# A change to a kernel

A Trainium2 kernel in raw Bass. Each change is traced through the code before it is run; then its result is given, and at the end why.

## The inputs

From the reference program:

~~~python
kernel_name = 'mk_lm_tower_d1_tok_ids1024_r4_347945'
~~~

The reference program's inputs, by name, type and shape:

~~~text
x: int32 [64, 256]
L0_tok_embed_table: float32 [32768, 256]
L0_attn_Wf: float32 [256, 256]
L0_attn_Wi: float32 [256, 256]
L0_attn_Wh: float32 [256, 256]
L0_ffn_fast_b: float32 [16, 16]
L0_ffn_w_fc: float32 [1024, 256]
L0_ffn_w_proj: float32 [256, 1024]
L0_ffn_u: float32 [1024, 16]
L0_ffn_v: float32 [16, 256]
L0_ffn_gate: float32 []
~~~

## The kernel

This version passes the check below. Parts that the changes do not touch are left out, as marked.

~~~python
from contextlib import ExitStack
import concourse.bass as bass
from concourse import mybir
ALU = mybir.AluOpType
ACT = mybir.ActivationFunctionType
AX = mybir.AxisListType.X
F32 = mybir.dt.float32
F16 = mybir.dt.float16
BF16 = mybir.dt.bfloat16
I32 = mybir.dt.int32
P = 128
SEQS, T = 64, 256
D = 256
V = 32768
HID = 1024
R = 16
CHUNK = 512
N = SEQS * T // CHUNK
TILES = CHUNK // P
KD = D // P
FC = HID // P
EPS = 1e-5
FMAX = 3.4028234663852886e38
# ... lines 24 to 27 left out
FIRST_LOOP, LAST_LOOP = 3, N - 4
def build(nc, ids, table, wf, wi, wh, fast_b, w_fc, w_proj, u, v, gate, out):
    ctx = ExitStack()
    with ctx:
        def sb(name, shape, dt=F32):
            return ctx.enter_context(nc.sbuf_tensor(name, shape, dt))
        def sem(name):
            return ctx.enter_context(nc.semaphore(name))
        ident = sb("ident", [P, P])
        w_hi = sb("w_hi", [P, KD, 6, P], F16)
        w_lo = sb("w_lo", [P, KD, 6, P], F16)
        w_back = sb("w_back", [P, 6])
        fc_t = sb("fc_t", [P, KD, HID], BF16)
        low_a = sb("low_a", [P, KD, P], F16)
        low_u = sb("low_u", [P, HID], F16)
        relu_scale = sb("relu_scale", [P, FC])
        proj_t = sb("proj_t", [P, FC, D], BF16)
        proj_scale = sb("proj_scale", [P, D])
        minus_half = sb("minus_half", [P, TILES])
# ... lines 47 to 54 stand in the diff
        moments = [sb(f"moments{k}", [P, TILES, 2]) for k in range(2)]
# ... lines 56 to 63 stand in the diff
        cand_lin = sb("cand_lin", [P, KD, CHUNK])
        cand = sb("cand", [P, KD, CHUNK])
        value = sb("value", [P, KD, CHUNK])
        hid = sb("hid", [P, KD, CHUNK])
        low = sb("low", [P, CHUNK], F16)
        relu = sb("relu", [P, 2, 2, CHUNK])
        sq = sb("sq", [P, 2, 2, CHUNK])
        sq_hi = sb("sq_hi", [P, FC, CHUNK], F16)
        sq_lo = sb("sq_lo", [P, FC, CHUNK], F16)
        y_sb = sb("y_sb", [P, TILES, D])
        out_sb = sb("out_sb", [P, 2, TILES, D])
        ids_sb = sb("ids_sb", [P, P], I32)
        ids_f = sb("ids_f", [P, 4, P])
        w_raw = sb("w_raw", [P, 6, D])
# ... lines 78 to 80 left out
        fc_raw = sb("fc_raw", [P, FC, D])
        fc_a = sb("fc_a", [P, FC, D])
        fc_b = sb("fc_b", [P, FC, D], BF16)
# ... lines 84 to 93 left out
        u_hi = sb("u_hi", [P, FC, R], F16)
# ... lines 95 to 107 left out
        v_sb = sb("v_sb", [R, D])
        fb_sb = sb("fb_sb", [R, R])
        fb_t = sb("fb_t", [R, R])
        a_sb = sb("a_sb", [R, D])
        a_sq = sb("a_sq", [R, D])
        a_ss = sb("a_ss", [R, 1])
        a_norm = sb("a_norm", [R, 1])
        a_pow = sb("a_pow", [R, 1], I32)
        a_inv = sb("a_inv", [R, 1])
        a_nb = sb("a_nb", [R, P])
        plus_half = sb("plus_half", [R, 1])
        ones = sb("ones", [P, P])
        a_hi = sb("a_hi", [P, KD, R], F16)
        turned = ctx.enter_context(nc.psum_tensor("turned", [P, 1024], F32))
        y_ps = ctx.enter_context(nc.psum_tensor("y_ps", [P, TILES, D], F32))
# ... lines 123 to 129 stand in the diff
        ids_in, w_in, fc_in, pj_in, low_in = (sem(x) for x in ("ids_in", "w_in", "fc_in", "pj_in", "low_in"))
        blank_ready, ident_ready, consts_ready = sem("blank_ready"), sem("ident_ready"), sem("consts_ready")
        dve_chain = sem("dve_chain")
        ids_turned, idx_ready, ids_masked = sem("ids_turned"), sem("idx_ready"), sem("ids_masked")
        w_scaled, w_turned, w_hi_ready, w_lo_ready = (sem(x) for x in ("w_scaled", "w_turned", "w_hi_ready", "w_lo_ready"))
        fb_turned, fb_ready, a_ready, a_copied, a_summed, a_rooted, a_scaled, a_turned, low_a_ready = (sem(x) for x in (
            "fb_turned", "fb_ready", "a_ready", "a_copied", "a_summed", "a_rooted", "a_scaled", "a_turned", "low_a_ready"))
        anorm_spread, bound_set, bound_spread, u_ready, u_turned, u_copied = (sem(x) for x in (
            "anorm_spread", "bound_set", "bound_spread", "u_ready", "u_turned", "u_copied"))
        abs_summed, u_scaled, diag_ready, scales_set = (sem(x) for x in (
# ... lines 140 to 159 stand in the diff
        value_ready = sem("value_ready")
        scanned = sem("scanned")
        hid_turned = sem("hid_turned")
        h1_ready = sem("h1_ready")
        low_done = sem("low_done")
        low_hi_ready = sem("low_hi_ready")
        low_ready = sem("low_ready")
        fc_done = sem("fc_done")
        relu_ready = sem("relu_ready")
        sq_ready = sem("sq_ready")
        sq_hi_ready = sem("sq_hi_ready")
        sq_lo_ready = sem("sq_lo_ready")
# ... lines 172 to 175 left out
        def wait(eng, s, count):
            if not isinstance(count, int) or count > 0:
                eng.wait_ge(s, count)
        def pass_on(eng, passed, n):
            if not isinstance(n, int):
                eng.sem_inc(passed, 1)
        def steps(eng, step):
            for n in range(FIRST_LOOP):
                step(n, n // 2, n % 2)
            with eng.Fori(0, (LAST_LOOP + 1 - FIRST_LOOP) // 2) as i:
                step(i * 2 + FIRST_LOOP, i + FIRST_LOOP // 2, FIRST_LOOP % 2)
                step(i * 2 + FIRST_LOOP + 1, i + (FIRST_LOOP + 1) // 2, (FIRST_LOOP + 1) % 2)
            for n in range(LAST_LOOP + 1, N + 1):
# ... lines 189 to 194 stand in the diff
            sp.dma_start(ids_sb[:, :], ids.rearrange("b (h p) -> (b h) p", p=P)).then_inc(ids_in, 16)
            for g, w in enumerate((wf, wi, wh)):
                sp.dma_start(w_raw[:, 2 * g:2 * g + 2, :], w.rearrange("(h p) d -> p h d", p=P)).then_inc(w_in, 16)
            sp.dma_start(v_sb[:, :], v[:, :]).then_inc(low_in, 16)
            sp.dma_start(fb_sb[:, :], fast_b[:, :]).then_inc(low_in, 16)
            sp.dma_start(gate_sb[:, :], gate.partition_broadcast(P)).then_inc(low_in, 16)
# ... lines 201 to 207 stand in the diff
                first = sp.snap(m * CHUNK) if not isinstance(m, int) else m * CHUNK
                sp.wait_ge(out_ready, m + 1)
                sp.dma_start(out[bass.ds(first, CHUNK), :].rearrange("(j p) d -> p j d", p=P),
                             out_sb[:, even, :, :]).then_inc(stored[even], 16)
            steps(sp, step)
            for s in stored:
                sp.wait_ge(s, 16 * (N // 2))
        @block.gpsimd
        def _(pool):
            pool.memset(ident[:, :], 0.0).then_inc(blank_ready, 1)
            pool.memset(minus_half[:, :], -0.5).then_inc(consts_ready, 1)
            pool.memset(plus_half[:, :], 0.5).then_inc(consts_ready, 1)
            pool.memset(ones[:, :], 1.0).then_inc(consts_ready, 1)
            pool.wait_ge(blank_ready, 1)
# ... lines 222 to 228 stand in the diff
                pool.tensor_copy(idx_now[:, par, :], idx_all[:, bass.ds(c * TILES, TILES)]).then_inc(idx_set, 1)
                pool.wait_ge(raw_cleared, c + 1)
                pool.wait_ge(idx_set, c + 1)
                pass_on(pool, pool_passed, c)
                for j in range(TILES):
                    pool.indirect_dma_start(
                        rows_raw[:, par, j, :], None, table,
                        bass.IndirectOffsetOnAxis(ap=idx_now[:, par, j:j + 1], axis=0),
                        bounds_check=V - 1, oob_is_err=False).then_inc(gathered[par], 16)
            def root(k, c):
                pool.wait_ge(moments_ready[k], TILES * (c + 1))
                pass_on(pool, pool_passed, c)
                pool.tensor_scalar(var_eps[k][:, :], moments[k][:, :, 1], EPS, None, ALU.add)\
# ... lines 242 to 254 left out
            def step(n, h, par):
                m = n - 1
                first = isinstance(n, int) and n == 1
                if known_below(n, N - 1) and not first:
                    root(0, n + 1)
                if isinstance(n, int) and n == 0:
# ... lines 261 to 264 left out
                if known_below(n, N):
                    for e in range(KD):
                        pool.wait_ge(cand_ready, 2 * n + e + 1)
                        wait(pool, scanned, 4 * (n - 1) + 2 * e + 2)
# ... lines 269 to 271 left out
                if isinstance(n, int) and n == 0:
                    root(1, n)
                    pool.wait_ge(u_scaled, 1)
                    pool.tensor_tensor(u_diag[:, :, :], ident[:, :].unsqueeze(1).to_broadcast([P, FC, P]),
                                       u_inv[:, :].unsqueeze(2).to_broadcast([P, FC, P]), ALU.mult)\
                        .then_inc(diag_ready, 1)
                if first:
                    root(0, n + 1)
                if known_below(n, N - 3) and not (isinstance(n, int) and n == 0):
                    clear(n + 3, 1 - par)
                    gather(n + 3, 1 - par)
                if not isinstance(n, int) or 0 < n < N:
                    root(1, n)
                if not isinstance(n, int) or n > 0:
                    wait(pool, stored[1 - par], (h if par else h - 1) * 16)
                    pool.wait_ge(h1_ready, m + 1)
                    pool.wait_ge(y_scaled, m + 1)
                    pool.tensor_tensor(out_sb[:, 1 - par, :, :], y_sb[:, :, :], h1[:, 1 - par, :, :], ALU.add)\
                        .then_inc(out_ready, 1)
            steps(pool, step)
        @block.scalar
        def _(act):
            act.wait_ge(fc_in, 16)
            for g in range(FC):
                act.activation(fc_a[:, g, :], fc_raw[:, g, :], ACT.Abs, accum_out=fc_s[:, 0, g:g + 1])\
                    .then_inc(abs_summed, 1)
            for b in range(3):
                act.wait_ge(w_turned, b + 1)
                act.activation(w_hi[:, :, :, :].rearrange("p k g e -> p (k g e)")[:, b * 512:(b + 1) * 512],
                               bank[b][:, :], ACT.Copy).then_inc(w_hi_ready, 1)
            act.wait_ge(pj_in, 16)
            for k in range(KD):
# ... lines 304 to 311 stand in the diff
                wait(act, fc_done, FC * m)
                act.activation(low[:, :], bank[0][:, :], ACT.Copy).then_inc(low_hi_ready, 1)
            def copy_fc(b):
                k, g = divmod(4 * b, FC)
                act.wait_ge(fc_turned, b + 1)
                act.activation(fc_t[:, k, g * P:(g + 4) * P], fc_area[b], ACT.Copy).then_inc(fc_copied, 1)
            def copy_proj(b):
                act.wait_ge(pj_turned, b + 1)
                act.activation(proj_t[:, 2 * b:2 * b + 2, :], y_ps[:, 2 * (b % 2):2 * (b % 2) + 2, :], ACT.Copy)\
                    .then_inc(pj_copied, 1)
            def step(n, h, par):
# ... lines 323 to 333 stand in the diff
                                (forget, ACT.Sigmoid, 0.0), (inp, ACT.Sigmoid, 0.0),
                                (cand_sig, ACT.Sigmoid, 0.0), (cand_lin, ACT.Identity, 0.5))):
                            g = min(q, 2)
                            act.wait_ge(gate_done, 6 * n + 3 * e + g + 1)
                            if q == 0:
                                wait(act, scanned, 4 * (n - 1) + 2 * e + 2)
                            if q == 1:
                                wait(act, value_ready, 2 * (n - 1) + e + 1)
                            if q >= 2:
# ... lines 343 to 350 stand in the diff
                            if isinstance(n, int) and (n, e, q) == (0, 0, 1):
                                act.wait_ge(a_ready, 1)
# ... lines 353 to 359 stand in the diff
                                    copy_fc(b)
                elif back:
                    low_high(m)
                if isinstance(n, int) and n == 1:
                    for b in range(2, 4):
                        copy_fc(b)
                    for b in range(2):
                        act.wait_ge(u_turned, b + 1)
                        act.activation(low_u[:, b * 512:(b + 1) * 512], y_half[b], ACT.Copy)\
                            .then_inc(u_copied, 1)
                for p in range(FC // 2):
                    if back:
                        for f in (2 * p, 2 * p + 1):
                            act.wait_ge(fc_done, FC * m + f + 1)
                            wait(act, sq_ready, 4 * m + p - 1)
                            act.activation(relu[:, p % 2, f % 2, :], bank[fc_bank[f]][:, :], ACT.Relu,
                                           scale=relu_scale[:, f:f + 1]).then_inc(relu_ready, 1)
                        act.wait_ge(relu_ready, FC * m + 2 * p + 2)
# ... lines 378 to 389 stand in the diff
            pe.wait_ge(ident_ready, 1)
            pe.wait_ge(ids_masked, 1)
            pe.transpose(y_ps[:, 0, 0:P], ids_f[:, 3, :], ident[:, :]).then_inc(ids_turned, 1)
            pe.wait_ge(w_scaled, 1)
            for b in range(3):
                for q in range(4):
                    k, g = divmod(4 * b + q, 6)
                    ins = pe.transpose(bank[b][:, q * P:(q + 1) * P], w_raw[:, g, k * P:(k + 1) * P], ident[:, :])
                ins.then_inc(w_turned, 1)
            def low_rank_product(p):
                if p == 0:
                    pe.wait_ge(low_in, 64)
                    pe.transpose(y_ps[0:R, 2, 32:32 + R], fb_sb[:, :], ident[0:R, 0:R]).then_inc(fb_turned, 1)
                if p == 1:
                    pe.wait_ge(fb_ready, 1)
                    pe.matmul(y_ps[0:R, 1, :], fb_t[:, :], v_sb[:, :], start=True, stop=True).then_inc(a_ready, 1)
                if p == 5:
                    pe.wait_ge(a_scaled, 2)
                    for k in range(KD):
                        pe.transpose(y_ps[:, 2, 64 + k * R:64 + (k + 1) * R], a_sb[:, k * P:(k + 1) * P],
# ... lines 410 to 423 stand in the diff
            def spread_proj_scale():
                pe.wait_ge(scales_set, KD)
                for k in range(KD):
                    ins = pe.matmul(y_ps[:, 3, k * P:(k + 1) * P], pj_b[:, k, :], ident[:, :], start=True, stop=True)
                ins.then_inc(pj_spread, 1)
            def turn_fc(b):
                if b >= 2:
                    pe.wait_ge(fc_copied, b - 1)
                for q in range(4):
                    k, g = divmod(4 * b + q, FC)
                    ins = pe.matmul(fc_area[b][:, q * P:(q + 1) * P], fc_b[:, g, k * P:(k + 1) * P], u_diag[:, g, :],
                                    start=True, stop=True)
                ins.then_inc(fc_turned, 1)
            def turn_u():
                for b in range(2):
                    pe.wait_ge(u_ready, b + 1)
                    for q in range(4):
                        ins = pe.transpose(y_half[b][:, q * P:(q + 1) * P],
                                           u_parts[:, 4 * b + q, :, :, :, :].rearrange("p a b c r -> p (a b c r)"),
                                           ident[:, :])
                    ins.then_inc(u_turned, 1)
            def turn_proj(b):
                pe.wait_ge(pj_ready, KD)
                if b < 2:
                    pe.wait_ge(u_copied, 2)
                else:
                    pe.wait_ge(pj_copied, b - 1)
                for f in range(2):
                    for k in range(KD):
                        ins = pe.transpose(y_ps[:, 2 * (b % 2) + f, k * P:(k + 1) * P],
# ... lines 454 to 461 stand in the diff
                    pe.wait_ge(gate_taken, 8 * n + 1)
# ... lines 463 to 478 stand in the diff
                            wait(pe, relu_ready, FC * (n - 2) + (6, 7, 8, 5)[p])
                            if isinstance(n, int) and n == 1:
                                pe.wait_ge(gate_taken, 8)
                            if isinstance(n, int) and n == 0:
                                pe.wait_ge(w_lo_ready, 3)
                        else:
                            pe.wait_ge(gate_taken, 8 * n + (2, 4)[p - 4])
# ... lines 486 to 516 stand in the diff
                    for b in range(2, 4):
                        turn_fc(b)
                    turn_u()
                    pe.wait_ge(fc_copied, 4)
                    pe.wait_ge(u_copied, 2)
                    pe.wait_ge(u_ready, 2)
                for f in range(FC):
                    if back:
                        if f == 1:
                            pe.wait_ge(low_ready, m + 1)
                            pe.wait_ge(low_hi_ready, m + 1)
                        elif f > 3:
                            pe.wait_ge(relu_ready, FC * m + f - 3)
                        elif front:
                            pe.wait_ge(gate_taken, 8 * n + (5, 0, 6, 8)[f])
                        else:
# ... lines 533 to 562 stand in the diff
                        pe.wait_ge(pj_copied, 4)
                    for f in range(FC):
                        if f % 2 == 0:
                            pe.wait_ge(sq_hi_ready, 4 * m + f // 2 + 1)
                            pe.wait_ge(sq_lo_ready, 4 * m + f // 2 + 1)
                        for j in range(TILES):
                            for part in (sq_hi, sq_lo):
                                ins = pe.matmul(y_ps[:, j, :], part[:, f, j * P:(j + 1) * P], proj_t[:, f, :],
                                                start=(f == 0 and j % 2 == 0 and part is sq_hi),
                                                stop=(f == FC - 1 and part is sq_lo), skip_group_check=True)
                    ins.then_inc(y_done, 1)
            steps(pe, step)
        @block.vector
        def _(dve):
            chain = [0]
            def mark(ins):
                chain[0] += 1
                return ins.then_inc(dve_chain, 1)
# ... lines 581 to 587 left out
            mark(dve.tensor_tensor(ids_f[:, 0, :], ids_f[:, 0, :], ids_f[:, 1, :], ALU.add))
# ... lines 589 to 593 left out
            mark(dve.scalar_tensor_tensor(ids_f[:, 1, :], ids_f[:, 0, :], -float(V), ids_f[:, 2, :], ALU.add, ALU.mult))
            settle()
            dve.tensor_scalar(ids_f[:, 3, :], ids_f[:, 1, :], float(V), None, ALU.add).then_inc(ids_masked, 1)
# ... lines 597 to 600 left out
            settle()
            mark(dve.tensor_scalar(w_max[:, :], w_max[:, :], 2.0 ** -60, None, ALU.max))
            settle()
            mark(dve.tensor_scalar(w_pow[:, :], w_max[:, :].bitcast(I32), EXPONENT, None, ALU.bitwise_and))
            settle()
            mark(dve.tensor_scalar(w_back[:, :], w_pow[:, :].bitcast(F32), 1 / W_TOP, None, ALU.mult))
            settle()
            mark(dve.reciprocal(w_inv[:, :], w_back[:, :]))
            settle()
            for g in range(6):
                ins = mark(dve.tensor_scalar(w_raw[:, g, :], w_raw[:, g, :], w_inv[:, g:g + 1], None, ALU.mult))
            settle()
            dve.tensor_copy(w_max[:, 0:1], w_inv[:, 0:1]).then_inc(w_scaled, 1)
# ... lines 614 to 626 stand in the diff
                dve.wait_ge(stats_ready[k], TILES * (c + 1))
                pass_on(dve, dve_passed, c)
                for j in range(TILES):
# ... lines 630 to 642 stand in the diff
                mark(dve.tensor_scalar(a_norm[:, :], a_norm[:, :], 2.0 ** -60, None, ALU.max))
                settle()
                mark(dve.tensor_scalar(a_pow[:, :], a_norm[:, :].bitcast(I32), EXPONENT, None, ALU.bitwise_and))
                settle()
                mark(dve.reciprocal(a_inv[:, :], a_pow[:, :].bitcast(F32)))
                settle()
                dve.wait_ge(consts_ready, 3)
                dve.wait_ge(a_copied, 1)
                dve.tensor_scalar(a_sb[:, :], a_sb[:, :], a_inv[:, :], LOW_TOP, ALU.mult, ALU.mult).then_inc(a_scaled, 1)
                dve.tensor_scalar(a_nb[:, :], ones[0:R, :], a_pow[:, :].bitcast(F32), None, ALU.mult).then_inc(a_scaled, 1)
            def split_low_rank():
                dve.wait_ge(a_turned, KD)
                a_cols = y_ps[:, 2, 64:64 + KD * R].rearrange("p (k r) -> p k r", k=KD)
                mark(dve.tensor_copy(a_hi[:, :, :], a_cols))
                settle()
                low_av = low_a[:, :, :].rearrange("p k (s a u r) -> p k s a u r", s=2, a=2, u=2)
                for s in range(2):
                    for q in range(2):
                        mark(dve.tensor_copy(low_av[:, :, s, 0, q, :], a_hi[:, :, :]))
                        mark(dve.tensor_tensor(low_av[:, :, s, 1, q, :], a_cols, a_hi[:, :, :], ALU.subtract))
                settle()
                dve.tensor_copy(a_nb[:, 0:1], a_inv[:, :]).then_inc(low_a_ready, 1)
            def over_rank(column):
                return column.unsqueeze(2).to_broadcast([P, FC, R])
            def halve_scales(scales, summed, width):
                dve.wait_ge(abs_summed, summed)
                mark(dve.tensor_scalar(scales[:, 0, :], scales[:, 0, :], 1 / width, 1e-5, ALU.mult, ALU.max))
# ... lines 670 to 676 left out
            def make_ternary(weights, below, scales, ternary, parts, ready):
                settle()
                for g in range(parts):
                    dve.scalar_tensor_tensor(ternary[:, g, :], weights[:, g, :], scales[:, 1, g:g + 1],
                                             below[:, g, :], ALU.is_gt, ALU.subtract).then_inc(ready, 1)
            def scale_u():
                dve.wait_ge(anorm_spread, 1)
# ... lines 684 to 689 left out
                mark(dve.tensor_reduce(u_sum[:, :], u_0[:, :, :], AX, ALU.add, apply_absolute_value=True))
# ... lines 691 to 695 left out
                mark(dve.scalar_tensor_tensor(bound[:, :], fc_s[:, 0, :], 256.0, bound[:, :], ALU.mult, ALU.add))
# ... lines 697 to 709 left out
            def split_u():
# ... lines 711 to 716 left out
                for q in range(4):
                    mark(dve.tensor_copy(u_parts[:, :, q // 2, q % 2, 0, :], u_hi[:, :, :]))
                    mark(dve.tensor_tensor(u_parts[:, :, q // 2, q % 2, 1, :], u_1[:, :, :], u_hi[:, :, :], ALU.subtract))
                settle()
                dve.tensor_copy(bound_2[:, :], bound_1[:, :]).then_inc(u_ready, 1)
            def set_output_scales():
# ... lines 723 to 725 left out
                mark(dve.tensor_reduce(bound_2[:, :], y_ps[:, 2, P:D], AX, ALU.max))
# ... lines 727 to 738 left out
            halve_scales(fc_s, FC, D)
            mark_below(fc_raw, fc_a, fc_s, range(2))
            guard(0, 64, 0)
            guard_sum(0, 0)
            dve.wait_ge(h0_ready, 1)
            measure(0, 0, h0[:, 0, :, :])
            for b in range(3):
                dve.wait_ge(w_hi_ready, b + 1)
                whole = [w[:, :, :, :].rearrange("p k g e -> p (k g e)")[:, b * 512:(b + 1) * 512] for w in (w_hi, w_lo)]
                dve.tensor_tensor(whole[1], bank[b][:, :], whole[0], ALU.subtract).then_inc(w_lo_ready, 1)
            normalise(0, 0, h0[:, 0, :, :])
            guard(1, 64, 1)
            guard_sum(1, 1)
            x_low(0, 0)
            def step(n, h, par):
# ... lines 754 to 762 stand in the diff
                    measure(0, n + 1, h0[:, 1 - par, :, :])
                if known_below(n, N - 1) and not first:
                    measure_next()
                if isinstance(n, int) and n == 0:
# ... lines 767 to 774 stand in the diff
                    dve.tensor_tensor(cand[:, e, :], cand_lin[:, e, :], cand_sig[:, e, :], ALU.max)\
                        .then_inc(cand_ready, 1)
                def scan(e):
                    dve.wait_ge(value_ready, 2 * n + e + 1)
                    wait(dve, hid_turned, n)
                    for s in range(CHUNK // T):
                        at = slice(s * T, (s + 1) * T)
                        dve.tensor_tensor_scan(hid[:, e, at], forget[:, e, at], value[:, e, at], 0.5,
                                               ALU.mult, ALU.add).then_inc(scanned, 1)
                if front:
                    candidate(0)
                if isinstance(n, int) and n == 0:
                    scale_low_rank()
                elif first:
                    split_u()
                elif known_below(n, N - 1) and not first:
# ... lines 791 to 796 stand in the diff
                        .then_inc(low_ready, 1)
                if known_below(n, N - 2):
                    guard(n + 2, 64 * (h + 2), par)
                if first:
                    set_output_scales()
                if front:
                    candidate(1)
                if isinstance(n, int) and n == 0:
                    x_low(0, 1)
                if first:
                    mark_below(pj_raw, pj_a, pj_s, range(KD))
                if front:
                    scan(1)
                if isinstance(n, int) and n == 0:
                    split_low_rank()
                if first:
                    make_ternary(pj_raw, pj_a, pj_s, pj_raw, KD, pj_ready)
                    measure_next()
                    normalise(0, n + 1, h0[:, 1 - par, :, :])
                for p in range(FC // 2):
                    if back:
                        dve.wait_ge(sq_ready, 4 * m + p + 1)
                        wait(dve, y_done, m)
                        dve.tensor_copy(sq_hi[:, 2 * p:2 * p + 2, :], sq[:, p % 2, :, :]).then_inc(sq_hi_ready, 1)
# ... lines 821 to 828 stand in the diff
                    wait(dve, out_ready, n - 1)
                    dve.tensor_tensor(h1[:, par, :, :], turned_rows, h0[:, par, :, :], ALU.add).then_inc(h1_ready, 1)
                    dve.wait_ge(h1_ready, n + 1)
                    measure(1, n, h1[:, par, :, :])
                if known_below(n, N - 2):
# ... lines 834 to 839 stand in the diff
                    spread_scales()
                if back:
                    dve.wait_ge(y_done, m + 1)
                    wait(dve, out_ready, m)
                    dve.wait_ge(u_ready, 2)
                    dve.tensor_tensor(y_sb[:, :, :], y_ps[:, :, :],
                                      proj_scale[:, :].unsqueeze(1).to_broadcast([P, TILES, D]), ALU.mult)\
                        .then_inc(y_scaled, 1)
            steps(dve, step)
def kernel(x, L0_tok_embed_table, L0_attn_Wf, L0_attn_Wi, L0_attn_Wh, L0_ffn_fast_b, L0_ffn_w_fc, L0_ffn_w_proj,
           L0_ffn_u, L0_ffn_v, L0_ffn_gate):
    import numpy as np
# ... lines 852 to 862 left out
    out = nc.dram_tensor("out", (SEQS * T, D), F32, kind="ExternalOutput").ap()
    build(nc, *aps, out)
    result = run_bass_kernel_spmd(nc, [arrays], core_ids=[0])
    return result.results[0]["out"].reshape(SEQS, T, D)
~~~

## The check

Each version is built for the chip and then run in the instruction-level simulator with its race detector on. The run must end, and the outputs must be finite and agree with the reference within bounds. A version can fail by a data race, a semaphore race, a deadlock, NaN or inf, wrong values, a read of memory that it has not written, or a refusal by the build. The simulator fills memory that was never written with NaN and refuses most reads of bytes that still belong to an earlier tile.

## Change 1, to the kernel above

~~~diff
--- before.py
+++ after.py
@@ -47,8 +47,7 @@
         idx_all = sb("idx_all", [P, N * TILES], I32)
         idx_now = sb("idx_now", [P, 2, TILES], I32)
         rows_raw = sb("rows_raw", [P, 2, TILES, D])
-        rows_pos = sb("rows_pos", [P, TILES, D])
-        rows_neg = sb("rows_neg", [P, TILES, D])
+        rows_fin = sb("rows_fin", [P, TILES, D])
         h0 = sb("h0", [P, 2, TILES, D])
         h1 = sb("h1", [P, 2, TILES, D])
         stats = [sb(f"stats{k}", [P, TILES, 6]) for k in range(2)]
@@ -56,8 +55,8 @@
         var_eps = [sb(f"var_eps{k}", [P, TILES]) for k in range(2)]
         rstd = [sb(f"rstd{k}", [P, TILES]) for k in range(2)]
         normed = [sb(f"normed{k}", [P, TILES, D]) for k in range(2)]
-        x_hi = [sb(f"x_hi{k}", [P, KD, CHUNK], F16) for k in range(2)]
-        x_lo = [sb(f"x_lo{k}", [P, KD, CHUNK], F16) for k in range(2)]
+        x_rows = [sb(f"x_rows{k}", [P, 2, TILES, D], F16) for k in range(2)]
+        x_cols = [sb(f"x_cols{k}", [P, 2 - k, 2, TILES, KD, P], F16) for k in range(2)]
         forget = sb("forget", [P, KD, CHUNK])
         inp = sb("inp", [P, KD, CHUNK])
         cand_sig = sb("cand_sig", [P, KD, CHUNK])
@@ -123,7 +122,6 @@
         bank = [ctx.enter_context(nc.psum_tensor(f"bank{k}", [P, CHUNK], F32)) for k in range(4)]
         gate_bank = (0, 1, 2, 3, 1, 2)
         fc_bank = (3, 0, 1, 2, 3, 0, 1, 2)
-        turned_cols = turned[:, :].rearrange("p (k t) -> p k t", k=KD)
         y_half = [y_ps[:, 2 * b:2 * b + 2, :].rearrange("p j d -> p (j d)") for b in range(2)]
         fc_area = [turned[:, 512 * (b % 2):512 * (b % 2 + 1)] for b in range(4)]
         turned_rows = turned[:, :].rearrange("p (j d) -> p j d", j=TILES)
@@ -140,20 +138,20 @@
             "abs_summed", "u_scaled", "diag_ready", "scales_set"))
         fc_ready, fc_turned, fc_copied, pj_ready, pj_turned, pj_copied, pj_spread = (sem(x) for x in (
             "fc_ready", "fc_turned", "fc_copied", "pj_ready", "pj_turned", "pj_copied", "pj_spread"))
-        pool_passed, dve_passed = sem("pool_passed"), sem("dve_passed")
+        pool_passed, dve_passed, sp_passed = sem("pool_passed"), sem("dve_passed"), sem("sp_passed")
         raw_cleared = sem("raw_cleared")
         idx_set = sem("idx_set")
         gathered = [sem("gathered_even"), sem("gathered_odd")]
-        raw_split = sem("raw_split")
+        raw_bounded = sem("raw_bounded")
         h0_ready = sem("h0_ready")
         stats_ready = [sem("stats_ready0"), sem("stats_ready1")]
         moments_ready = [sem("moments_ready0"), sem("moments_ready1")]
         var_ready = [sem("var_ready0"), sem("var_ready1")]
         rstd_ready = [sem("rstd_ready0"), sem("rstd_ready1")]
         normed_ready = [sem("normed_ready0"), sem("normed_ready1")]
-        x_turned = [sem("x_turned0"), sem("x_turned1")]
         x_hi_ready = [sem("x_hi_ready0"), sem("x_hi_ready1")]
         x_lo_ready = [sem("x_lo_ready0"), sem("x_lo_ready1")]
+        x_landed = [sem("x_landed0"), sem("x_landed1")]
         gate_done = sem("gate_done")
         gate_taken = sem("gate_taken")
         cand_ready = sem("cand_ready")
@@ -189,6 +187,8 @@
                 step(n, n // 2, n % 2)
         def known_below(n, limit):
             return not isinstance(n, int) or n < limit
+        def x_part(k, par, part):
+            return x_cols[k][:, par, part, :, :, :]
         block = ctx.enter_context(nc.Block())
         @block.sync
         def _(sp):
@@ -201,7 +201,23 @@
             sp.dma_start(u_raw[:, :, :], u.rearrange("(g p) r -> p g r", p=P)).then_inc(low_in, 16)
             sp.dma_start(fc_raw[:, :, :], w_fc.rearrange("(g p) d -> p g d", p=P)).then_inc(fc_in, 16)
             sp.dma_start(pj_raw[:, :, :], w_proj.rearrange("(g p) f -> p g f", p=P)).then_inc(pj_in, 16)
+            def turn_rows(k, c, par):
+                for part, ready in enumerate((x_hi_ready[k], x_lo_ready[k])):
+                    sp.wait_ge(ready, c + 1)
+                    pass_on(sp, sp_passed, c)
+                    sp.dma_start_transpose(x_part(k, par, part).rearrange("p j k t -> p (j k) t"),
+                                           x_rows[k][:, part, :, :].rearrange("p j d -> p (j d)"))\
+                        .then_inc(x_landed[k], 16)
+            turn_rows(0, 0, 0)
             def step(n, h, par):
+                if known_below(n, N - 1):
+                    wait(sp, gate_done, 6 * n)
+                    pass_on(sp, sp_passed, n)
+                    turn_rows(0, n + 1, 1 - par)
+                if known_below(n, N):
+                    wait(sp, fc_done, FC * n)
+                    pass_on(sp, sp_passed, n)
+                    turn_rows(1, n, 0)
                 if isinstance(n, int) and n == 0:
                     return
                 m, even = n - 1, 1 - par
@@ -222,7 +238,7 @@
             pool.affine_select(out=ident[:, :], in_=ident[:, :], compare_op=ALU.not_equal, fill=1.0, base=0,
                                pattern=[[-1, P]], channel_multiplier=1).then_inc(ident_ready, 1)
             def clear(c, par):
-                wait(pool, raw_split, 2 * (c - 1))
+                wait(pool, h0_ready, c - 1)
                 pass_on(pool, pool_passed, c)
                 pool.memset(rows_raw[:, par, :, :], 0.0).then_inc(raw_cleared, 1)
             def gather(c, par):
@@ -304,8 +320,9 @@
                 act.activation(pj_a[:, k, :], pj_raw[:, k, :], ACT.Abs, accum_out=pj_s[:, 0, k:k + 1])\
                     .then_inc(abs_summed, 1)
             def x_high(k, c):
-                act.wait_ge(x_turned[k], c + 1)
-                act.activation(x_hi[k][:, :, :], turned_cols, ACT.Copy).then_inc(x_hi_ready[k], 1)
+                act.wait_ge(normed_ready[k], TILES * (c + 1))
+                wait(act, x_landed[k], 32 * c)
+                act.activation(x_rows[k][:, 0, :, :], normed[k][:, :, :], ACT.Copy).then_inc(x_hi_ready[k], 1)
             x_high(0, 0)
             def low_high(m):
                 act.wait_ge(low_done, m + 1)
@@ -323,11 +340,6 @@
                 m = n - 1
                 front = known_below(n, N)
                 back = not isinstance(n, int) or n > 0
-                def columns():
-                    wait(act, fc_done, FC * m)
-                    x_high(1, m)
-                if back and not front:
-                    columns()
                 if front:
                     for e in range(KD):
                         for q, (dst, func, bias) in enumerate((
@@ -343,8 +355,6 @@
                                 wait(act, cand_ready, 2 * (n - 1) + e + 1)
                             act.activation(dst[:, e, :], bank[gate_bank[3 * e + g]][:, :], func, bias=bias,
                                            scale=w_back[:, 2 * g + e:2 * g + e + 1]).then_inc(gate_taken, 1)
-                            if back and (e, q) == (0, 1):
-                                columns()
                             if isinstance(n, int) and (n, e, q) == (0, 0, 0):
                                 act.wait_ge(fb_turned, 1)
                                 act.activation(fb_t[:, :], y_ps[0:R, 2, 32:32 + R], ACT.Copy).then_inc(fb_ready, 1)
@@ -353,7 +363,9 @@
                                 act.activation(a_sb[:, :], y_ps[0:R, 1, :], ACT.Copy).then_inc(a_copied, 1)
                                 act.activation(a_sq[:, :], y_ps[0:R, 1, :], ACT.Square, accum_out=a_ss[:, :])\
                                     .then_inc(a_summed, 1)
-                            if back and (e, q) == (1, 0):
+                            if (e, q) == (1, 0) and known_below(n, N - 1) and not (isinstance(n, int) and n == 1):
+                                x_high(0, n + 1)
+                            if back and (e, q) == (1, 1):
                                 low_high(m)
                             if isinstance(n, int) and (n, e, q) == (1, 1, 1):
                                 for b in range(2):
@@ -378,12 +390,13 @@
                         wait(act, sq_lo_ready, 4 * m + p - 1)
                         act.activation(sq[:, p % 2, :, :], relu[:, p % 2, :, :], ACT.Square)\
                             .then_inc(sq_ready, 1)
-                    if p == 1 and known_below(n, N - 1):
-                        act.wait_ge(gate_done, 6 * (n + 1))
-                        x_high(0, n + 1)
                     if isinstance(n, int) and n == 1:
+                        if p == 1:
+                            x_high(0, n + 1)
                         for b in ((0,), (1,), (2, 3), ())[p]:
                             copy_proj(b)
+                if front:
+                    x_high(1, n)
             steps(act, step)
         @block.tensor
         def _(pe):
@@ -410,14 +423,6 @@
                                      ident[0:R, 0:R]).then_inc(a_turned, 1)
                     pe.matmul(y_ps[:, 2, 0:R], a_nb[:, :], ident[0:R, 0:R], start=True, stop=True)\
                         .then_inc(anorm_spread, 1)
-            def turn(k, c):
-                pe.wait_ge(normed_ready[k], TILES * (c + 1))
-                for e in range(KD):
-                    for j in range(TILES):
-                        ins = pe.transpose(turned_cols[:, e, j * P:(j + 1) * P],
-                                           normed[k][:, j, e * P:(e + 1) * P], ident[:, :])
-                ins.then_inc(x_turned[k], 1)
-            turn(0, 0)
             def turn_bound():
                 pe.wait_ge(bound_set, 1)
                 pe.transpose(y_ps[:, 2, P:D], bound_b[:, :], ident[:, :]).then_inc(bound_spread, 1)
@@ -454,8 +459,7 @@
                                            pj_raw[:, k, (2 * b + f) * P:(2 * b + f + 1) * P], ident[:, :])
                 ins.then_inc(pj_turned, 1)
             def low_rank(n, m, front):
-                pe.wait_ge(x_hi_ready[1], m + 1)
-                pe.wait_ge(x_lo_ready[1], m + 1)
+                pe.wait_ge(x_landed[1], 32 * (m + 1))
                 if isinstance(n, int) and n == 1:
                     pe.wait_ge(low_a_ready, 1)
                 if front:
@@ -463,16 +467,16 @@
                 else:
                     pe.wait_ge(relu_ready, FC * (n - 2) + 6)
                 for k in range(KD):
-                    pe.matmul(bank[0][:, :], low_a[:, k, :], x_hi[1][:, k, :], start=(k == 0), stop=False)
-                    ins = pe.matmul(bank[0][:, :], low_a[:, k, :], x_lo[1][:, k, :], start=False, stop=(k == KD - 1))
+                    for part in range(2):
+                        ins = pe.matmul(bank[0][:, :], low_a[:, k, :], x_part(1, 0, part)[:, :, k, :],
+                                        start=(k == 0 and part == 0), stop=(k == KD - 1 and part == 1))
                 ins.then_inc(low_done, 1)
             def step(n, h, par):
                 m = n - 1
                 front = known_below(n, N)
                 back = not isinstance(n, int) or n > 0
                 if front:
-                    pe.wait_ge(x_hi_ready[0], n + 1)
-                    pe.wait_ge(x_lo_ready[0], n + 1)
+                    pe.wait_ge(x_landed[0], 32 * (n + 1))
                     for p in range(6):
                         e, g = divmod(p, 3)
                         if p < 4:
@@ -486,31 +490,24 @@
                         q = 2 * g + e
                         for k in range(KD):
                             for w in (w_hi, w_lo):
-                                for x in (x_hi, x_lo):
-                                    ins = pe.matmul(bank[gate_bank[p]][:, :], w[:, k, q, :], x[0][:, k, :],
-                                                    start=(k == 0 and w is w_hi and x is x_hi),
-                                                    stop=(k == KD - 1 and w is w_lo and x is x_lo))
+                                for part in range(2):
+                                    ins = pe.matmul(bank[gate_bank[p]][:, :], w[:, k, q, :],
+                                                    x_part(0, par, part)[:, :, k, :],
+                                                    start=(k == 0 and w is w_hi and part == 0),
+                                                    stop=(k == KD - 1 and w is w_lo and part == 1))
                         ins.then_inc(gate_done, 1)
-                        if back and p == 1:
-                            pe.wait_ge(h1_ready, n)
-                            turn(1, m)
-                        if back and p == 3:
+                        if back and p == 4:
                             low_rank(n, m, True)
                         if isinstance(n, int) and n == 0:
                             low_rank_product(p)
                         if isinstance(n, int) and (n, p) == (1, 4):
-                            pe.wait_ge(x_hi_ready[1], 1)
-                            pe.wait_ge(x_lo_ready[1], 1)
+                            pe.wait_ge(h1_ready, 1)
                             pe.wait_ge(fc_ready, FC)
                             pe.wait_ge(diag_ready, 1)
                             for b in range(2):
                                 turn_fc(b)
                 elif back:
-                    pe.wait_ge(h1_ready, n)
-                    turn(1, m)
                     low_rank(n, m, False)
-                if isinstance(n, int) and n == 0:
-                    turn(0, 1)
                 if isinstance(n, int) and n == 1:
                     turn_bound()
                     spread_proj_scale()
@@ -533,30 +530,23 @@
                             pe.wait_ge(relu_ready, FC * (n - 2) + (5, 0, 7, 8)[f])
                         dst = bank[fc_bank[f]]
                         for k in range(KD):
-                            pe.matmul(dst[:, :], fc_t[:, k, f * P:(f + 1) * P], x_hi[1][:, k, :],
-                                      start=(k == 0), stop=False)
-                            pe.matmul(dst[:, :], fc_t[:, k, f * P:(f + 1) * P], x_lo[1][:, k, :],
-                                      start=False, stop=False)
+                            for part in range(2):
+                                pe.matmul(dst[:, :], fc_t[:, k, f * P:(f + 1) * P], x_part(1, 0, part)[:, :, k, :],
+                                          start=(k == 0 and part == 0), stop=False)
                         if f == 0:
                             pe.wait_ge(low_ready, m + 1)
                         pe.matmul(dst[:, :], low_u[:, f * P:(f + 1) * P], low[:, :], start=False, stop=True)\
                             .then_inc(fc_done, 1)
-                    if f == 3 and known_below(n, N - 1) and not (isinstance(n, int) and n == 0):
-                        wait(pe, x_hi_ready[1], n)
-                        wait(pe, x_lo_ready[1], n)
-                        turn(0, n + 1)
                     if isinstance(n, int) and n == 1 and f in (1, 2, 4, 5):
                         turn_proj((1, 2, 4, 5).index(f))
-                if front:
-                    pe.wait_ge(scanned, 4 * (n + 1))
-                    ahead = min(n + 2, N) if isinstance(n, int) else n + 2
-                    pe.wait_ge(x_hi_ready[0], ahead)
-                    pe.wait_ge(x_lo_ready[0], ahead)
-                    for j in range(TILES):
-                        for e in range(KD):
-                            ins = pe.transpose(turned_rows[:, j, e * P:(e + 1) * P],
-                                               hid[:, e, j * P:(j + 1) * P], ident[:, :])
-                    ins.then_inc(hid_turned, 1)
+                    if front and f == 5:
+                        pe.wait_ge(scanned, 4 * (n + 1))
+                        wait(pe, h1_ready, n)
+                        for j in range(TILES):
+                            for e in range(KD):
+                                ins = pe.transpose(turned_rows[:, j, e * P:(e + 1) * P],
+                                                   hid[:, e, j * P:(j + 1) * P], ident[:, :])
+                        ins.then_inc(hid_turned, 1)
                 if back:
                     wait(pe, y_scaled, m)
                     if isinstance(n, int) and n == 1:
@@ -614,13 +604,12 @@
             def guard(c, wait_h, par):
                 dve.wait_ge(gathered[par], wait_h)
                 wait(dve, h0_ready, c)
-                dve.tensor_scalar(rows_pos[:, :, :], rows_raw[:, par, :, :], 0.0, FMAX, ALU.max, ALU.min)\
-                    .then_inc(raw_split, 1)
-                dve.tensor_scalar(rows_neg[:, :, :], rows_raw[:, par, :, :], 0.0, -FMAX, ALU.min, ALU.max)\
-                    .then_inc(raw_split, 1)
+                dve.tensor_scalar(rows_fin[:, :, :], rows_raw[:, par, :, :], -FMAX, FMAX, ALU.max, ALU.min)\
+                    .then_inc(raw_bounded, 1)
             def guard_sum(c, par):
-                dve.wait_ge(raw_split, 2 * (c + 1))
-                dve.tensor_tensor(h0[:, par, :, :], rows_pos[:, :, :], rows_neg[:, :, :], ALU.add).then_inc(h0_ready, 1)
+                dve.wait_ge(raw_bounded, c + 1)
+                dve.scalar_tensor_tensor(h0[:, par, :, :], rows_raw[:, par, :, :], 0.0, rows_fin[:, :, :],
+                                         ALU.min, ALU.max).then_inc(h0_ready, 1)
             def measure(k, c, rows):
                 for j in range(TILES):
                     dve.bn_stats(stats[k][:, j, :], rows[:, j, :]).then_inc(stats_ready[k], 1)
@@ -630,13 +619,14 @@
                     dve.bn_aggr(moments[k][:, j, :], stats[k][:, j, :]).then_inc(moments_ready[k], 1)
             def normalise(k, c, rows):
                 dve.wait_ge(rstd_ready[k], c + 1)
-                wait(dve, x_turned[k], c)
+                wait(dve, x_hi_ready[k], c)
+                wait(dve, x_lo_ready[k], c)
                 for j in range(TILES):
                     dve.tensor_scalar(normed[k][:, j, :], rows[:, j, :], moments[k][:, j, 0:1],
                                       rstd[k][:, j:j + 1], ALU.subtract, ALU.mult).then_inc(normed_ready[k], 1)
             def x_low(k, c):
                 dve.wait_ge(x_hi_ready[k], c + 1)
-                dve.tensor_tensor(x_lo[k][:, :, :], turned_cols, x_hi[k][:, :, :], ALU.subtract)\
+                dve.tensor_tensor(x_rows[k][:, 1, :, :], normed[k][:, :, :], x_rows[k][:, 0, :, :], ALU.subtract)\
                     .then_inc(x_lo_ready[k], 1)
             def scale_low_rank():
                 dve.wait_ge(a_rooted, 1)
@@ -754,9 +744,6 @@
                 m = n - 1
                 front = known_below(n, N)
                 back = not isinstance(n, int) or n > 0
-                def x_low_1(m):
-                    wait(dve, fc_done, FC * m)
-                    x_low(1, m)
                 first = isinstance(n, int) and n == 1
                 def measure_next():
                     dve.wait_ge(h0_ready, n + 2)
@@ -767,8 +754,6 @@
                     normalise(0, 1, h0[:, 1, :, :])
                     mark_below(fc_raw, fc_a, fc_s, range(2, FC))
                     make_ternary(fc_raw, fc_a, fc_s, fc_b, FC, fc_ready)
-                if back:
-                    x_low_1(m)
                 def candidate(e):
                     dve.wait_ge(gate_taken, 8 * n + 4 * e + 4)
                     wait(dve, value_ready, 2 * (n - 1) + e + 1)
@@ -791,6 +776,8 @@
                     normalise(0, n + 1, h0[:, 1 - par, :, :])
                 if front:
                     scan(0)
+                if known_below(n, N - 1) and not (isinstance(n, int) and n <= 1):
+                    x_low(0, n + 1)
                 if back:
                     dve.wait_ge(low_hi_ready, m + 1)
                     dve.tensor_tensor(low[64:P, :], bank[0][64:P, :], low[64:P, :], ALU.subtract)\
@@ -821,8 +808,7 @@
                         dve.wait_ge(sq_hi_ready, 4 * m + p + 1)
                         dve.tensor_tensor(sq_lo[:, 2 * p:2 * p + 2, :], sq[:, p % 2, :, :],
                                           sq_hi[:, 2 * p:2 * p + 2, :], ALU.subtract).then_inc(sq_lo_ready, 1)
-                    if p == 1 and known_below(n, N - 1) and not (isinstance(n, int) and n == 0):
-                        dve.wait_ge(gate_done, 6 * (n + 1))
+                    if p == 1 and first:
                         x_low(0, n + 1)
                 if front:
                     dve.wait_ge(hid_turned, n + 1)
@@ -834,6 +820,8 @@
                     guard_sum(n + 2, par)
                 if front:
                     normalise(1, n, h1[:, par, :, :])
+                if front:
+                    x_low(1, n)
                 if isinstance(n, int) and n == 0:
                     halve_scales(pj_s, FC + KD, HID)
                     scale_u()
~~~

### Trace

1. Hunks in order.
- SBUF: `rows_pos`/`rows_neg` become `rows_fin`. `x_hi`/`x_lo` become fp16 `x_rows[k]` [P,2,4,256] and `x_cols[k]` [P,2-k,2,4,2,128].
- `turned_cols` is removed.
- Semaphores: `sp_passed`, `raw_bounded`, `x_landed[k]` are added; `raw_split` and `x_turned` go.
- `x_part` selects a slot and part of `x_cols`.
- SP: `turn_rows` issues two DMA transposes per chunk, each +16 on `x_landed[k]`.
- Pool: `clear` waits on `h0_ready`.
- ACT: `x_high` casts `normed` into `x_rows`. `columns` goes; `x_high` and `low_high` move.
- PE: `turn` goes, matmuls read `x_part`, `low_rank` moves to p=4, hid transposes move to f=5.
- DVE: new `guard`/`guard_sum`, new waits in `normalise`, `x_low` on rows, calls moved.

2. Guard arithmetic. `rows_fin` = clamp(x, -FMAX, FMAX) and h0 = max(min(x,0), rows_fin). For x=3 this is max(0,3)=3. For x=-3 it is max(-3,-3)=-3. Finite rows are unchanged, as in the old sum.

3. Can `clear` wipe `rows_raw` before `guard_sum`, now its last reader, is done? `clear(c)` reuses the slot of chunk c-2, whose `guard_sum` raises `h0_ready` to c-1. `wait(pool, h0_ready, c - 1)` matches: `clear(4)` in step 1 waits for 3, made by `guard_sum(2)` in DVE step 0. `rows_fin` is rewritten behind `wait(dve, h0_ready, c)` and read behind `raw_bounded >= c+1`.

4. `x_rows`. Part 0 is written by `x_high`, part 1 by `x_low`, and each DMA waits for `ready >= c+1`. Could chunk c overwrite rows still being transposed? `wait(act, x_landed[k], 32 * c)` covers both DMAs of c-1. The second of those waited for `x_lo_ready >= c`, so the read of part 0 by `x_low(c-1)` is over too. `x_low(c)` follows through `x_hi_ready >= c+1`. `normed[k]` is rewritten only after `x_hi_ready` and `x_lo_ready` reach c, which covers its two readers.

5. `x_cols`. Slot 1-par of k=0 receives chunk n+1 and was last read by the gates of chunk n-1, which end at `gate_done` = 6n; SP waits for exactly that. At n=5, par=1, slot 0 held chunk 4 and the wait is 30. k=1 has one slot. `turn_rows(1, n, 0)` overwrites chunk n-1, read by `low_rank` and the fc matmuls of step n. `fc_done >= 8n` comes from the last of those, and the Trainium skill, TensorE: Matmul & The Clock Gate, states that matmuls finish in program order. PE reads behind `32*(n+1)` and `32*(m+1)`, so the first reads follow SP's prologue call and SP step 0.

6. Can a wait on `x_landed` be met by the wrong DMA? The Trainium skill, DMA: Bandwidth & Descriptors, warns that transfers in flight on one semaphore fill each other's count. All waits are at multiples of 32, the sum of both parts. The DMAs of chunk c are issued after `x_hi_ready >= c+1`, which ACT raises only after seeing 32c. No later increment can help reach 32c. PE's own wait also precedes them: `x_high(0,n+1)` follows `gate_done >= 6n+4`, and `turn_rows(1,n)` follows `fc_done`. The peak is 1024, the same as 64×16 on `gathered`.

7. Transpose legality. The same DMA page requires SP or ACT, a 2-byte dtype, an SBUF destination and partitions in multiples of 16: SP, fp16, `x_cols` and 128 satisfy these. It counts all transposes from SP as one stream, so the two-stream corruption does not arise. The Pool gathers do not transpose. Part offsets are 2048 bytes, so alignment follows the tensor base.
Layout: the source column is j·256+k·128+d, block 2j+k, and the destination `(j k)` is also 2j+k. `x_part(...)[:, :, k, :]` yields 4×128 = 512 tokens in order j·128+t, as before. How the builder pairs a 2-D source with a 3-D destination, the Trainium skill does not say.

8. PSUM `turned`. The removed PE waits on `x_hi_ready`/`x_lo_ready` guarded reads of `turned_cols`, which no longer exist. The remaining readers are the `h1` add and `copy_fc`. The hid transposes of step n wait for `h1_ready >= n`. In step 1 `turn_fc(0..1)` waits for `h1_ready >= 1`, and f=5 comes after `pe.wait_ge(fc_copied, 4)`. The f=5 block sits outside `if back`, so step 0 also raises `hid_turned`. It falls between complete fc groups and uses other banks.

9. Bank 0 and `low`. `low_rank` keeps `gate_taken >= 8n+1`, and p=5 writes bank 2. fc f=1 waits for `low_ready` and `low_hi_ready`. The removed `fc_done` waits in `columns` and `x_low_1` leave `low` covered by `wait(act, fc_done, FC * m)` in `low_high`, with DVE behind `low_hi_ready`.

10. Cycles, middle trip n=5.
- ACT after (1,0) needs `normed_ready[0] >= 28`. DVE's `normalise(0,6)` precedes it, needing `gate_taken` 44, `rstd` from the start of Pool step 5, and `x_lo_ready[0] >= 6` from step 4.
- `x_low(0,6)` then finds `x_hi_ready` 7.
- `low_rank` needs `x_landed[1] >= 160`, from SP step 4, which needs only step-4 work.
- PE at f=5 needs `scanned >= 24`. `scan(1)` precedes DVE's sq loop and needs no fc result. f=6 and f=7 follow.
- ACT ends with `x_high(1,5)`, needing `normalise(1,5)`. That needs `hid_turned` 6 and `root(1,5)`, which Pool runs before its `y_scaled` wait.
- SP step 5 starts after `out_ready >= 4`, from Pool step 4.
No wait points forward in a loop.

11. First and last trips.
- n=0: `normalise(0,1)` comes early, `x_high(0,1)` at (1,0), `x_low(0,1)` after `candidate(1)`. `x_low(1,0)` waits on the end of ACT step 0, which needs nothing from `scale_u`.
- n=1: `normalise(0,2)` precedes DVE's sq loop, `x_high(0,2)` comes at ACT p=1, and `x_low(0,2)` at DVE p=1.
- k=0 calls stop at n=30 and k=1 calls at n=31 on ACT, DVE and SP alike.
- n=32: `low_rank` waits for 1024, reached in SP step 31.

12. Space. Freed: 4096 + 8192 bytes. Added: 8192 + 12288 bytes. Growth is 8192 bytes per partition. The printed tensors total about 181 KiB against roughly 208 KiB. The declarations of `pj_raw`, `pj_a`, `u_parts` and others are left out, so the total cannot be formed.

13. Weighing. No printed line gives a race, a cycle or a changed value. The riskiest new access is the transpose into the single slot `x_cols[1]`, closed by `wait(sp, fc_done, FC * n)` and read behind `pe.wait_ge(x_landed[1], 32 * (m + 1))`. What remains possible is a build refusal over space or the transpose form, then a layout mismatch; neither follows from the printed code. The forecast is a pass.

Verdict before the run: it passes the check (chance of passing: 64 in 100).

### Result

The version failed with a data race.

~~~text
PsumBankConflict: PSUM bank conflict (core 0): DVE READ(y_ps) and the earlier PE WRITE(y_ps) both use PSUM bank 3, partitions 0-31, and nothing orders them: the earlier instruction is PE instruction #66 and engine DVE is only synchronized with PE instructions through #65.
Prior Instruction I-1388 :  PE Matmult out=[dt.float32@y_ps_set+512:[[1024, 128], [1, 16]]] in=[dt.float32@ident_set:[[128, 16], [1, 16]], dt.float32@a_nb_set:[[128, 16], [1, 128]]] start_tensor_calc=True stop_tensor_calc=True tile_size=(32, 128) tile_position=(0, 0)  update:S[anorm_spread]++1
Current Instruction I-3192 : DVE TensorCopy wait:S[a_turned]>=2 out=[dt.float16@a_hi_set:[[32, 128], [1, 32]]] in=[dt.float32@y_ps_set+576:[[1024, 128], [1, 32]]]  update:S[dve_chain]++1
~~~

## Trying a fix

DVE's copy into `a_hi` (I-3192) reads `y_ps` columns 576 to 607 behind `a_turned >= 2`. PE's `a_nb` matmul (#66, I-1388) writes columns 512 to 527 of the same bank. It follows the two counted transposes, so DVE is synchronized only through #65.

Before the change, DVE first ran `x_low(0, 1)` behind `x_hi_ready[0] >= 2`. ACT raised that after `x_turned[0]`, signalled by PE's `turn(0, 1)`, issued after #66. Moving `x_high(0, n + 1)` to `(1, 0)` and removing that turn cut this chain.

`split_low_rank` must wait for `anorm_spread`, which #66 itself raises. This also orders its later `a_nb[:, 0:1]` write after PE's read. `scale_u` already has the wait, but too late.

~~~diff
--- before.py
+++ after.py
@@ -643,4 +643,5 @@
             def split_low_rank():
                 dve.wait_ge(a_turned, KD)
+                dve.wait_ge(anorm_spread, 1)
                 a_cols = y_ps[:, 2, 64:64 + KD * R].rearrange("p (k r) -> p k r", k=KD)
                 mark(dve.tensor_copy(a_hi[:, :, :], a_cols))
~~~

The wait puts every read of `a_cols`, and the write to `a_nb`, after matmul #66. That matmul needs only `a_scaled >= 2` and gates already supplied, both before `split_low_rank`, so no cycle arises. `anorm_spread` is raised once and `scale_u` asks for the same 1. PE's next printed write to this bank waits for `bound_set`. No space is added. The remaining risks lie in later steps: the transposed layout, or an ordering that rested on left-out lines. Chance of passing: 71 in 100.

The patched version passed the check.

The pass confirms that the added wait on `anorm_spread` orders the read after the matmul; the patched version was not run on a chip. It cures the fault and keeps the whole change. The "must" of the try is too strong: by the printed code, issuing the `a_nb` matmul ahead of the two transposes would also let `a_turned >= 2` cover it, but that was not tried. The layout doubt named in the forecast did not come true.

## Why change 1 failed

The rule comes from the Trainium skill, PSUM — Partial Sum Buffer: two engines in one bank and quadrant collide even at different addresses. By the same page an overlap on a chip raises a collision error and can corrupt the read; whether the timing ever overlaps there was not run.

The trace in hindsight. Step 8 listed what the removed waits guarded directly, "reads of `turned_cols`, which no longer exist", and examined only `turned`. It did not ask what else `x_turned` ordered. No step visited `y_ps`, although `low_rank_product` and `split_low_rank` are both printed.

Step 11 came closest: "`x_low(0,1)` after `candidate(1)`" was checked for cycles only. Listing what DVE knows of PE at `split_low_rank` would have shown the gap. `candidate(1)` reaches `gate_done` 6, which is raised before the p=5 product. `a_turned` reaches the two transposes and no further. In the failing version the printed wait on `anorm_spread` stands only in `scale_u`, which runs later.

Step 13's "No printed line gives a race" is false. The counts in steps 3, 5, 10 and 12 recount correctly. The trace also missed a second unordered pair from the same lost order: at the end of `split_low_rank` DVE writes `a_nb[:, 0:1]`, and nothing printed in the failing version puts that write after matmul #66's read of `a_nb`. The run stopped at the bank conflict, and the added wait orders both.

To carry over. When a change deletes a PE instruction whose semaphore other engines waited on, even through a third engine, list the earlier PE instructions that this wait also covered, with the PSUM they write and the SBUF they read. Then check, by bank and 32-partition quadrant and not by address, that every later ScalarE or VectorE access to that PSUM still follows them, and that every later write to that SBUF does too, the one-off setup code of the first trips included.
